# A change to a kernel

A Trainium2 kernel in raw Bass. Each change is traced through the code before it is run; then its result is given, and at the end why.

## The inputs

From the reference program:

~~~python
kernel_name = 'mk_seq_postln_d1_jaxref_r8_343fdb'
_drawn_inputs = setup_inputs
def setup_inputs(seed: int=0):
    np.random.seed(seed)
    _w = jnp.asarray
    def _L0_attn_setup():
        import jax, jax.numpy as jnp
        import numpy as np
        NUM_HEADS = 16
        HIDDEN = 128
        HEAD_DIM = HIDDEN // NUM_HEADS
        B, L = (2, 256)
        key = jax.random.key(seed)
        ks = jax.random.split(key, 5)
        scale = 1.0 / np.sqrt(HIDDEN)
        return {'x': jax.random.normal(ks[0], (B, L, HIDDEN), dtype=jnp.float32), 'Wq': jax.random.normal(ks[1], (HIDDEN, HIDDEN), dtype=jnp.float32) * scale, 'Wk': jax.random.normal(ks[2], (HIDDEN, HIDDEN), dtype=jnp.float32) * scale, 'Wv': jax.random.normal(ks[3], (HIDDEN, HIDDEN), dtype=jnp.float32) * scale, 'Wo': jax.random.normal(ks[4], (HIDDEN, HIDDEN), dtype=jnp.float32) * scale}
    _L0_attn_in = _L0_attn_setup()
    def _L0_ffn_setup():
        import jax, jax.numpy as jnp
        import numpy as np
        B, L, D = (2, 128, 128)
        HID, E, K = (256, 8, 2)
        key = jax.random.key(seed)
        ks = jax.random.split(key, 4)
        std = 0.02
        return {'x': jax.random.normal(ks[0], (B, L, D), dtype=jnp.float32), 'router_scale': jnp.ones((D,), dtype=jnp.float32), 'router_w': jax.random.normal(ks[1], (D, E), dtype=jnp.float32) * std, 'gating_w': jax.random.normal(ks[2], (E, 2, HID, D), dtype=jnp.float32) * std, 'linear_w': jax.random.normal(ks[3], (E, HID, D), dtype=jnp.float32) * std, 'per_expert_scale': jnp.ones((E,), dtype=jnp.float32)}
    _L0_ffn_in = _L0_ffn_setup()
    _d = {'L0_attn_x': _L0_attn_in['x'], 'L0_attn_Wq': _L0_attn_in['Wq'], 'L0_attn_Wk': _L0_attn_in['Wk'], 'L0_attn_Wv': _L0_attn_in['Wv'], 'L0_attn_Wo': _L0_attn_in['Wo'], 'L0_ffn_router_scale': _L0_ffn_in['router_scale'], 'L0_ffn_router_w': _L0_ffn_in['router_w'], 'L0_ffn_gating_w': _L0_ffn_in['gating_w'], 'L0_ffn_linear_w': _L0_ffn_in['linear_w'], 'L0_ffn_per_expert_scale': _L0_ffn_in['per_expert_scale']}
    _x0 = _d['L0_attn_x']
    _d['L0_attn_x'] = jax.random.normal(jax.random.fold_in(jax.random.key(seed), 1), (1, 2048, 128), dtype=_x0.dtype)
    del _x0
    return _d
def setup_inputs(seed=0):
    import zlib
    import numpy as np
    out = dict(_drawn_inputs(seed))
    spreads = {'L0_ffn_router_scale': (1.0, 0.6), 'L0_ffn_per_expert_scale': (1.0, 0.6)}
    factors = {'L0_attn_Wq': 3.459,
     'L0_ffn_router_w': 8.0,
     'L0_ffn_gating_w': 8.0,
     'L0_ffn_linear_w': 8.0}
    for name, (base, spread) in spreads.items():
        noise = np.random.default_rng([zlib.crc32(name.encode()), seed]).standard_normal(out[name].shape)
        drawn = base * np.exp(spread * noise) if base else spread * noise
        out[name] = jnp.asarray(drawn.astype(out[name].dtype))
    for name, factor in factors.items():
        out[name] = (out[name] * factor).astype(out[name].dtype)
    return out
~~~

## The kernel

This version passes the check below. Parts that the changes do not touch are left out, as marked.

~~~python
from contextlib import ExitStack
import concourse.bass as bass
from concourse import mybir
from concourse.alu_op_type import AluOpType as ALU
F32 = mybir.dt.float32
F32R = mybir.dt.float32r
BF16 = mybir.dt.bfloat16
I32 = mybir.dt.int32
U32 = mybir.dt.uint32
ACT = mybir.ActivationFunctionType
AX = mybir.AxisListType
P = 128
D = 128
T = 2048
CHUNKS = T // P
GROUP = 4
GROUPS = CHUNKS // GROUP
PAIR = 2
PAIRS = CHUNKS // PAIR
# ... lines 20 to 23 left out
H, HD = 16, 8
HE = HD + 1
KV = H * HE * HD
HEADS = [(0, 6), (6, 12), (12, 16)]
E, K, HID = 8, 2, 256
HB = HID // P
REGION = T + P
SPARE = E * REGION
BUFS = 16
FULL = T * K // P
TILES = FULL + E - 1
QUOTA = [0]
for _chunks in (8, 12):
    QUOTA.append((_chunks * P * K - E * (P - 1) + P - 1) // P)
QUOTA.append(TILES)
PHASES = len(QUOTA) - 1
EARLY = 2
MOST = max(b - a for a, b in zip(QUOTA, QUOTA[1:]))
CUM0 = 4
# ... lines 43 to 49 left out
for _name, _n in (("tri", P), ("stri", P), ("ident", P), ("ones", P), ("centre", D + E), ("block", H * HE), ("desc", GROUP * E),
                  ("tok", CHUNKS * K), ("ebase", E), ("tile", MOST), ("row", MOST), ("euler", GROUP), ("half", 2 * GROUP), ("pad", PADS)):
# ... lines 52 to 54 left out
class Steps:
    def __init__(self, eng, sem):
        self.eng, self.sem, self.base, self.n = eng, sem, 0, 0
    def start(self, base):
        self.base, self.n = base, 0
    def ready(self, last=0):
        self.eng.wait_ge(self.sem, self.base + self.n - last)
    def did(self, ins):
        ins.then_inc(self.sem, 1)
        self.n += 1
    def chain(self, ins):
        self.did(ins)
        self.ready()
def build(nc, xT, wqkv, wo, rw, rscale, pes, gate_w, lin_w, consts, out):
    zbuf = nc.dram_tensor("zbuf", (SPARE + NSPARE * P, ROW), F32, kind="Internal").ap()
    both = nc.dram_tensor("both", (K * T + PADS * P, D), F32, kind="Internal").ap()
    with ExitStack() as ctx:
# ... lines 72 to 75 left out
        def sem(name):
            return ctx.enter_context(nc.semaphore(name))
        C = sb("C", [P, NCONST])
# ... lines 79 to 90 left out
        xTs = sb("xTs", [P, CHUNKS, P])
# ... lines 92 to 94 left out
        v1 = sb("v1", [P, 2 * GROUP, H * HE])
        kv = sb("kv", [P, GROUP, KV])
        prod = sb("prod", [P, KV])
        num = sb("num", [P, H * HE])
        den = sb("den", [P, H])
        rden = sb("rden", [P, H])
# ... lines 101 to 103 left out
        state_m = sb("state_m", [P, 2, H * HE])
        pads = sb("pads", [P, PADS, ROW])
        zero = sb("zero", [P, H * HE])
        y = sb("y", [P, 2 * GROUP, D + E])
        junk = sb("junk", [P, D])
        rows = sb("rows", [P, CHUNKS, K, ROW])
        ssq = sb("ssq", [P, CHUNKS])
        vare = sb("vare", [P, GROUPS, 2, GROUP])
        root = sb("root", [P, GROUPS, 2, GROUP])
        R = {n: sb("r_" + n, [P, GROUP, E]) for n in ("eq1", "key1", "rest", "eq2", "key2")}
        R1 = {n: sb("r_" + n, [P, GROUP]) for n in ("m1", "k1", "m2", "k2", "gap", "dlog", "elog", "esum")}
        ind = sb("ind", [P, GROUP * E], BF16)
        stri_b = sb("stri_b", [P, P], BF16)
# ... lines 117 to 119 left out
        pe12 = sb("pe12", [P, K, GROUP, E])
        pe_of = sb("pe_of", [P, K, GROUP])
        w12 = sb("w12", [P, K, GROUP])
        base = sb("base", [P, E])
        base2 = sb("base2", [P, E])
        pos12 = sb("pos12", [P, K, GROUP, E])
        slot = sb("slot", [P, GROUPS, K, GROUP], I32)
        cnt_i = sb("cnt_i", [P, E], I32)
        nt_i = sb("nt_i", [P, E], I32)
        nt_s = sb("nt_s", [P, E], I32)
        cum = [sb(f"cum{i}", [P, CUM0 + E]) for i in range(4)]
        mcum = sb("mcum", [P, E + 1])
        taken = sb("taken", [P, E])
        done_rows = sb("done_rows", [P, PHASES + 1, E + 1])
        moved = sb("moved", [P, E])
        skip0 = sb("skip0", [P, E])
        skip = sb("skip", [P, E])
        past = sb("past", [1, MOST, E])
        pskip = sb("pskip", [1, MOST, E])
        te_f = sb("te_f", [1, MOST])
        tr_f = sb("tr_f", [1, MOST])
        tile_e = sb("tile_e", [1, TILES], I32)
# ... lines 142 to 148 left out
        pl = sb("pl", [P, CHUNKS, K, D])
        s1, s2, res = pl[:, :, 0], pl[:, :, 1], pl[:, :, 0]
        fstat = sb("fstat", [P, CHUNKS, 6])
        fmv = sb("fmv", [P, CHUNKS, 2])
        fvar = sb("fvar", [P, CHUNKS])
        frs = sb("frs", [P, CHUNKS])
        fshift = sb("fshift", [P, CHUNKS])
        B = [bank(f"bank{i}", [P, 512]) for i in range(8)]
        qkv_ps = B[0]
        pre_ps = B[2:5]
        state_ps = B[5][:, 0:H * HE]
        qT_ps = B[1][:, 0:P]
# ... lines 161 to 167 stand in the diff
        c_loaded = sem("c_loaded")
        wr_loaded = sem("wr_loaded")
        wg_loaded = [sem(f"wg_loaded{i}") for i in range(GROUP)]
        wl_loaded = sem("wl_loaded")
        xT_loaded = [sem(f"xT_loaded{j}") for j in range(GROUP + 2)]
        set_up = sem("set_up")
        zero_done = sem("zero_done")
        pool_set_up = sem("pool_set_up")
        state_zero = sem("state_zero")
        qkv_done = sem("qkv_done")
        act_in = sem("act_in")
# ... lines 179 to 199 left out
        ssq_done = sem("ssq_done")
        vare_done = sem("vare_done")
        esum_done = sem("esum_done")
# ... lines 203 to 206 left out
        elog_done = sem("elog_done")
        ind_done = sem("ind_done")
        rank_done = sem("rank_done")
        rank_used = sem("rank_used")
        route_done = sem("route_done")
        wr0_loaded = sem("wr0_loaded")
        scattered = [sem(f"scattered{g}") for g in range(GROUPS)]
# ... lines 214 to 225 left out
        yp_done = sem("yp_done")
        yout_done = sem("yout_done")
# ... lines 228 to 235 left out
        fvar_done = sem("fvar_done")
        frs_done = sem("frs_done")
        fshift_done = sem("fshift_done")
        res_done = sem("res_done")
        res_v_done = sem("res_v_done")
        stored = sem("stored")
# ... lines 242 to 247 stand in the diff
            return rows[:, c, 0, 0:D]
        def total_of(g):
            c = slice(PAIR * g, PAIR * g + PAIR)
            return sum_ps[g].rearrange("p (c d) -> p c d", d=D) if g in PE_PAIRS else s2[:, c, :]
        def exists(g, m):
            return not isinstance(g, int) or 0 <= GROUP * g + m < CHUNKS
        def groups(eng, step, start=lambda g: None):
            for m in range(-3, 6):
                step(0, m, None)
            for g in range(1, GROUPS - 1):
# ... lines 258 to 260 left out
            start(GROUPS - 1)
            for m in range(2, 6):
                step(GROUPS - 1, m, m - 2)
        def at(k):
            return slice(k, k + 1) if isinstance(k, int) else bass.ds(k, 1)
        def after(eng, signal, count):
            if not (isinstance(count, int) and count <= 0):
                eng.wait_ge(signal, count)
        def logits_of(g):
            c = GROUP * (g % 2)
            return y[:, c:c + GROUP, D:D + E]
# ... lines 272 to 278 stand in the diff
                    if first <= k - lag < TILES:
                        stage(k - lag, (k - lag) % BUFS)
        block = ctx.enter_context(nc.Block())
        @block.sync
        def _(sp):
            sp.dma_start(w_qkv[:, :], wqkv).then_inc(w_loaded, 16)
# ... lines 285 to 295 left out
            for i in range(GROUP):
# ... lines 297 to 299 left out
                if i == 0:
                    load(GROUP + 1, 2 * GROUP, CHUNKS)
# ... lines 302 to 320 left out
            def fetch_phase(p):
                ahead = range(QUOTA[p], QUOTA[p] + (8 if p == 0 else 0))
# ... lines 323 to 325 left out
                if p == PHASES - 1:
# ... lines 327 to 331 left out
                for k in range(ahead.stop, QUOTA[p + 1]):
# ... lines 333 to 355 left out
        def _(pool):
# ... lines 357 to 363 left out
            def outer(g, m):
                n, s = GROUP * g + m, m % GROUP
                pool.wait_ge(phi_done, n + 1)
                pool.wait_ge(act_in, 3 * (n + 1))
                after(pool, pre_done, 3 * (n - GROUP + 1))
                a = v1[:, n % (2 * GROUP), :].rearrange("p (h e) -> p h e", e=HE).unsqueeze(3).to_broadcast([P, H, HE, HD])
                b = qk[:, s, D:2 * D].rearrange("p (h d) -> p h d", d=HD).unsqueeze(2).to_broadcast([P, H, HE, HD])
                pool.tensor_tensor(kv[:, s, :].rearrange("p (h e d) -> p h e d", e=HE, d=HD), a, b,
                                   ALU.mult).then_inc(kv_done, 1)
# ... lines 373 to 376 left out
            def scatter(g, part=range(GROUP)):
                pool.wait_ge(route_done, g + 1)
                for j in part:
                    if is_last(g) and j >= GROUP // 2:
# ... lines 381 to 387 left out
            def step(g, m, route):
                n = GROUP * g + m + 2
                if n < CHUNKS - 1:
                    outer(g, m + 2)
                if n == CHUNKS - 1:
                    scatter(1, (1,))
                if m == GROUP + 1 and not is_last(g):
# ... lines 395 to 406 left out
            for g in range(GROUPS):
                for m in range(2, 6):
                    step(g, m, None)
            last = GROUPS - 1
            scatter(last - 1)
            roots(last)
            pool.wait_ge(dlog_done, GROUPS)
            pool.tensor_tensor(R1["elog"][:, :], const("euler"), R1["dlog"][:, :], ALU.pow).then_inc(elog_done, 1)
            def place(k):
                b = k % BUFS
                pool.wait_ge(yout_done, k + 1)
# ... lines 418 to 429 left out
            def add(g):
                c = slice(PAIR * g, PAIR * g + PAIR)
                pool.wait_ge(pl_loaded[g], 16)
                pool.tensor_tensor(s1[:, c, :], pl[:, c, 0, :], pl[:, c, 1, :], ALU.add).then_inc(s1_done, 1)
            for g in range(PAIRS + 2):
                if g in POOL_PAIRS:
                    add(g)
# ... lines 437 to 439 left out
        def _(pe):
            def project(g, m):
                n = GROUP * g + m
                pe.wait_ge(xT_loaded[n if n < GROUP else GROUP + (n >= 2 * GROUP)], 16)
                after(pe, act_in, 3 * n)
                pe.matmul(qkv_ps[:, 0:3 * D], xTs[:, n, :], w_qkv[:, :], start=True, stop=True)\
                  .then_inc(qkv_done, 1)
            def prefix(g, m):
                n, s = GROUP * g + m, m % GROUP
                pe.wait_ge(phi_done, n + 1)
                if n == 0:
                    pe.wait_ge(c_loaded, 16)
                after(pe, qT_done, n)
                pe.transpose(qT_ps, qk[:, s, 0:D], const("ident")).then_inc(qTp_done, 1)
                pe.wait_ge(kv_done, n + 1)
                for b, (h0, h1) in enumerate(HEADS):
                    after(pe, pre_used, 3 * (n - 1) + b + 1 if not isinstance(g, int) or n else 0)
                    c0, c1 = h0 * HE * HD, h1 * HE * HD
                    pe.matmul(pre_ps[b][:, 0:c1 - c0], const("tri"), kv[:, s, c0:c1], start=True, stop=True)\
                      .then_inc(pre_done, 1)
            def state(g, m):
                n, s = GROUP * g + m, m % GROUP
                pe.wait_ge(state_used, n + 1)
                pe.matmul(state_ps, qk[:, s, D:2 * D], v1[:, n % (2 * GROUP), :], start=False, stop=False,
                          skip_group_check=True).then_inc(state_done, 1)
            def inter(g, m):
                n = GROUP * g + m
                pe.wait_ge(qT_done, n + 1)
                after(pe, o_done, n)
                pe.matmul(inter_ps, qT[:, m % 2, :], state_m[:, m % 2, :], start=True, stop=True)\
                  .then_inc(inter_done, 1)
            def turn_o(g, m):
                n = GROUP * g + m
                pe.wait_ge(o_done, n + 1)
                after(pe, y_used, n)
                after(pe, ssq_done, n)
# ... lines 476 to 489 left out
                pe.matmul(fold_ps, w_on[:, :], const("centre"), start=True, stop=True).then_inc(folded, 1)
            def ranks(g):
                pe.wait_ge(ind_done, g + 1)
                if g == 0:
                    pe.wait_ge(set_up, 3)
                else:
# ... lines 496 to 503 stand in the diff
                n = GROUP * E
                pe.matmul(to[:, 0:n], stri_b[:, :], ind[:, :], start=False, stop=False)
                for by in range(1, GROUP + 1):
                    mm = pe.matmul(to[:, by * E:], ones_b[:, :], ind[:, 0:n + E - by * E], start=False,
                                   stop=by == GROUP)
                mm.then_inc(rank_done, 1)
            def clear_state():
                pe.matmul(state_ps, zero[:, 0:P], zero[:, :], start=True, stop=False, skip_group_check=True)\
                  .then_inc(state_zero, 1)
            def keep_warm(n, to=B[6]):
                for _ in range(n):
                    pe.matmul(to[:, 0:H * HE], zero[:, 0:P], zero[:, :], start=True, stop=True)
            last = GROUPS - 1
            expert = [pe.alloc_register(f"expert{b}") for b in range(4)]
            def look_up(k):
                if k in QUOTA:
                    pe.wait_ge(table_done, QUOTA.index(k) + 1)
                pe.reg_load(expert[k % 4], tile_e[0:1, at(k)])
            def expert_of(k):
                return pe.snap(expert[k % 4], min_val=0, max_val=E - 1)
            def turn_in(k, b):
                pe.wait_ge(zin_loaded[b], 16 * (k // BUFS + 1))
                if k < EARLY:
                    after(pe, zinT_done, k)
                elif k == EARLY:
                    pe.wait_ge(pre_used, 3 * CHUNKS)
                pe.transpose(zinT_ps(k), zin[:, b, 0:D], const("ident")).then_inc(zinTp_done, 1)
            def gates(k, b):
                e = expert_of(k)
                w = w_g[:, bass.ds(e, 1), :].rearrange("p e h -> p (e h)")
                pe.wait_ge(zinT_done, max(k + 1, EARLY))
                if k < EARLY:
                    pe.wait_ge(qT_done, CHUNKS)
                after(pe, act_done, k - 1)
                pe.matmul(gate_ps[b % 2][:, :], zinT[:, b % 2, :], w, start=True, stop=True).then_inc(gate_done, 1)
                if k + 1 < TILES:
                    look_up(k + 1)
            def output(k, b):
                e = expert_of(k)
# ... lines 543 to 551 stand in the diff
                mm.then_inc(yp_done, 1)
            def turn_act(k, b):
                pe.wait_ge(act_done, k + 1)
                for h in range(HB):
                    mm = pe.transpose(actT_ps[b % 2][:, h * P:(h + 1) * P], act[:, b % 2, h * P:(h + 1) * P],
                                      const("ident"))
                mm.then_inc(actTp_done, 1)
# ... lines 559 to 561 left out
            def step(g, m, route):
                if isinstance(g, int) and g == 0 and m < 2:
                    if m < 0:
                        project(g, m + 3)
# ... lines 566 to 569 left out
                    if m == 0:
                        prefix(0, 0)
                        project(g, m + 3)
                        fold_router()
                    if m == 1:
                        state(0, 0)
                        inter(0, 0)
# ... lines 577 to 593 stand in the diff
                    pe.wait_ge(rank_used, last)
                    pe.wait_ge(act_in, 3 * CHUNKS)
                    turn_in(0, 0)
                if is_last(g) and m == GROUP + 1:
                    gates(0, 0)
                    gates(1, 1)
                    turn_in(2, 2)
                if exists(g, m - 2):
                    turn_o(g, m - 2)
                if exists(g, m - 1):
                    if not (is_last(g) and m == GROUP):
                        state(g, m - 1)
                    inter(g, m - 1)
                if route == 0:
                    ranks(g - 1)
                if is_last(g) and m == GROUP:
                    turn_in(1, 1)
                if exists(g, m - 2):
                    put_out(g, m - 2)
                if is_last(g) and m < GROUP:
                    keep_warm(4, B[1])
                if is_last(g) and m == GROUP:
# ... lines 616 to 621 left out
            pe.wait_ge(yout_done, TILES)
# ... lines 623 to 626 left out
            keep_warm(16, B[4])
# ... lines 628 to 633 left out
        def _(ac):
            def inputs(g, m):
                n = GROUP * g + m
                ac.wait_ge(qkv_done, n + 1)
                after(ac, phi_done, n - 1)
                ac.activation(eqk[:, m % 2, :], qkv_ps[:, 0:2 * D], ACT.Exp).then_inc(act_in, 1)
                ac.activation(rqk[:, m % 2, :], qkv_ps[:, 0:2 * D], ACT.Relu).then_inc(act_in, 1)
                after(ac, state_done, n - 2 * GROUP + 1)
                after(ac, kv_done, n - 2 * GROUP + 1)
                ac.activation(v1[:, n % (2 * GROUP), :].rearrange("p (h e) -> p h e", e=HE)[:, :, 0:HD],
                              qkv_ps[:, 2 * D:3 * D].rearrange("p (h d) -> p h d", d=HD),
                              ACT.Copy).then_inc(act_in, 1)
            def copy_qT(g, m):
                n = GROUP * g + m
                ac.wait_ge(qTp_done, n + 1)
                after(ac, inter_done, n - 1)
                ac.copy(qT[:, m % 2, :], qT_ps).then_inc(qT_done, 1)
            def copy_oT(g, m):
                n = GROUP * g + m
                ac.wait_ge(oTp_done, n + 1)
                after(ac, y_done, n - 1)
                ac.copy(oT[:, m % 2, :], oT_ps).then_inc(oT_done, 1)
            def copy_y(g, m):
                n = GROUP * g + m
                ac.wait_ge(y_done, n + 1)
                after(ac, z_done, n - 2 * GROUP + 1)
                after(ac, ind_done, n // GROUP - 1)
                ac.copy(y[:, n % (2 * GROUP), :], y_ps).then_inc(y_used, 1)
                after(ac, ssq_done, n)
                ac.activation(junk[:, :], y_ps[:, 0:D], ACT.Square,
                              accum_out=ssq[:, n:n + 1]).then_inc(ssq_done, 1)
            def variances(g):
                c = slice(GROUP * g, GROUP * g + GROUP)
                ac.wait_ge(ssq_done, GROUP * g + GROUP)
# ... lines 668 to 670 left out
            def normalise(g, chunks=range(GROUP)):
                ac.wait_ge(root_done, g + 1)
                for i in chunks:
                    c = GROUP * g + i
                    ac.activation(rows[:, c, :, 0:D],
                                  y[:, c % (2 * GROUP), 0:D].unsqueeze(1).to_broadcast([P, K, D]), ACT.Copy,
                                  scale=root[:, g, 0, i:i + 1]).then_inc(z_done, 1)
# ... lines 678 to 684 left out
            def exp_logits(g):
                ac.wait_ge(dlog_done, g + 1)
                ac.activation(R1["elog"][:, :], R1["dlog"][:, :], ACT.Exp).then_inc(elog_done, 1)
                ac.wait_ge(elog_done, g + 1)
                ac.activation(R1["esum"][:, :], R1["elog"][:, :], ACT.Copy, bias=1.0).then_inc(esum_done, 1)
# ... lines 690 to 693 left out
            def cast_constants():
                ac.wait_ge(c_loaded, 16)
                ac.copy(stri_b[:, :], const("stri")).then_inc(set_up, 1)
# ... lines 697 to 699 left out
            last = GROUPS - 1
            def copy_zinT(k, b):
                ac.wait_ge(zinTp_done, k + 1)
                after(ac, gate_done, k - 1)
# ... lines 704 to 711 left out
            def step(g, m, route):
                if is_last(g) and m == GROUP - 1:
# ... lines 714 to 716 left out
                if exists(g, m + 3):
# ... lines 718 to 726 left out
                if exists(g, m - 1) and not (g == 0 and m == 1):
                    copy_qT(g, m - 1)
                if is_last(g) and m == GROUP:
                    copy_zinT(0, 0)
                if is_last(g) and m == GROUP + 1:
                    gelu_gate(0, 0)
                    gelu_gate(1, 1)
                    copy_zinT(2, 2)
                if exists(g, m - 2):
# ... lines 736 to 746 stand in the diff
            def beside(k, b):
                if 3 <= k < 3 + GROUP // 2:
                    normalise(last, (k - 3,))
            tiles(ac, (0, EARLY + 1, copy_zinT), (1, EARLY, gelu_gate), (2, 0, copy_actT), (0, 0, beside))
            for b in range(BUFS):
                ac.wait_ge(placed[b], 16 * ((TILES - b + BUFS - 1) // BUFS))
# ... lines 753 to 758 left out
                ac.wait_ge(fshift_done, g + 1)
                ac.wait_ge(frs_done, g + 1)
                for j in range(PAIR):
                    i = PAIR * g + j
                    ac.activation(res[:, i, :], total_of(g)[:, j, :], ACT.Identity, bias=fshift[:, i:i + 1],
                                  scale=frs[:, i:i + 1]).then_inc(res_done, 1)
# ... lines 765 to 774 stand in the diff
                               const("tok").rearrange("p (c r) -> p c r", r=K)).then_inc(set_up, 1)
                st.did(ve.tensor_copy(base[:, :], const("ebase")))
            def heads(t, n=H):
                return t.rearrange("p (h e) -> p h e", e=HE)
            def features(g, m):
                n, s = GROUP * g + m, m % GROUP
                ve.wait_ge(act_in, 3 * n + 2)
                after(ve, state_done, n - GROUP + 1)
                after(ve, kv_done, n - GROUP + 1)
                ve.scalar_tensor_tensor(out=qk[:, s, :], in0=eqk[:, m % 2, :], scalar=1.0, in1=rqk[:, m % 2, :],
                                        op0=ALU.min, op1=ALU.add).then_inc(phi_done, 1)
            def mask_state(g, m):
                n = GROUP * g + m
                if isinstance(g, int) and n < 1:
                    ve.wait_ge(state_zero, 1)
                else:
                    ve.wait_ge(state_done, n)
                after(ve, inter_done, n - 1)
                if n == 0:
                    ve.wait_ge(c_loaded, 16)
                ve.tensor_tensor(state_m[:, m % 2, :], state_ps, const("block"), ALU.mult).then_inc(state_used, 1)
            def attend(g, m, between):
                n, s = GROUP * g + m, m % GROUP
                q = qk[:, s, 0:D].rearrange("p (h d) -> p h d", d=HD)
                if exists(g, m + 3) and n:
                    features(g, m + 3)
                for b, (h0, h1) in enumerate(HEADS):
                    ve.wait_ge(pre_done, 3 * n + b + 1)
                    if b == 0:
                        after(ve, summed, n)
                    nh = h1 - h0
                    cols = nh * HE * HD
                    ve.tensor_tensor(
                        prod[:, h0 * HE * HD:h1 * HE * HD].rearrange("p (h e d) -> p h e d", e=HE, d=HD),
                        pre_ps[b][:, 0:cols].rearrange("p (h e d) -> p h e d", e=HE, d=HD),
                        q[:, h0:h1, :].unsqueeze(2).to_broadcast([P, nh, HE, HD]), ALU.mult).then_inc(pre_used, 1)
                    between(b)
                ve.wait_ge(pre_used, 3 * (n + 1))
                after(ve, inter_used, n)
                ve.tensor_reduce(num[:, :], prod[:, :].rearrange("p (c d) -> p c d", d=HD), AX.X,
                                 ALU.add).then_inc(summed, 1)
# ... lines 816 to 818 left out
                if exists(g, m + 1):
# ... lines 820 to 823 left out
                after(ve, o_done, n)
                ve.tensor_tensor(inter_ps, inter_ps, num[:, :], ALU.add).then_inc(inter_used, 1)
# ... lines 826 to 832 left out
                ve.wait_ge(rden_done, n + 1)
                after(ve, oTp_done, n - 1)
                ve.tensor_tensor(o[:, m % 2, :].rearrange("p (h d) -> p h d", d=HD), heads(inter_ps)[:, :, 0:HD],
                                 rden[:, :].unsqueeze(2).to_broadcast([P, H, HD]), ALU.mult).then_inc(o_done, 1)
                between(8)
            def by_token(t):
# ... lines 839 to 854 stand in the diff
            def copy(out, a, last=0):
                st.ready(last)
                st.did(ve.tensor_copy(out, a))
            desc = const("desc").rearrange("p (c e) -> p c e", e=E)
            A = {n: t[:, :, :] for n, t in R.items()} | {n: t[:, :] for n, t in R1.items()}
            def cols(g):
                return slice(GROUP * g, GROUP * g + GROUP)
            def choose(g, i):
                logit = logits_of(g)
                if i == 3:
                    ve.wait_ge(y_used, GROUP * g + GROUP)
                    reduce(A["m1"], logit, ALU.max)
                if i == 4:
                    tt(A["eq1"], logit, by_token(A["m1"]), ALU.is_equal)
                    tt(A["key1"], A["eq1"], desc, ALU.mult)
                if i == 5:
                    reduce(A["k1"], A["key1"], ALU.max)
                    tt(A["ind1"], desc, by_token(A["k1"]), ALU.is_equal)
                if i == 6:
                    st.ready()
                    st.did(ve.scalar_tensor_tensor(out=A["rest"], in0=A["ind1"], scalar=BELOW, in1=logit,
                                                   op0=ALU.mult, op1=ALU.add))
                    reduce(A["m2"], A["rest"], ALU.max)
                if i == 7:
                    tt(A["eq2"], A["rest"], by_token(A["m2"]), ALU.is_equal)
                    tt(A["key2"], A["eq2"], desc, ALU.mult)
                if i == 8:
                    reduce(A["k2"], A["key2"], ALU.max)
                    tt(A["ind2"], desc, by_token(A["k2"]), ALU.is_equal)
                    tt(A["gap"], A["m2"], A["m1"], ALU.subtract, last=1)
                    st.ready(1)
                    ve.tensor_tensor(ind[:, :].rearrange("p (c e) -> p c e", e=E), A["ind1"], A["ind2"],
                                     ALU.add).then_inc(ind_done, 1)
            def scale_gap(g):
                st.ready()
                ve.wait_ge(root_done, g + 1)
                ve.tensor_tensor(A["dlog"], A["gap"], root[:, g, 1], ALU.mult).then_inc(dlog_done, 1)
            def weigh_and_place(g, i):
                if i == 3:
                    ve.wait_ge(rank_done, g + 1)
                    ve.wait_ge(ind_done, g + 1)
                    tt(pos12[:, :, :, :],
                       by_rank(rank_ps[g][:, 0:GROUP * E].rearrange("p (c e) -> p c e", e=E)), ind12[:, :, :, :],
                       ALU.mult, last=1)
# ... lines 899 to 926 stand in the diff
                                     root[:, g, 0, i:i + 1], None, ALU.mult).then_inc(v_z_done, 1)
            def table(p, i):
                n = QUOTA[p + 1] - QUOTA[p]
                a, b = CONST["tile"]
                num_t = C[0:1, a:a + n]
                a, b = CONST["row"]
                num_r = C[0:1, a:a + n]
# ... lines 934 to 971 stand in the diff
            def activate(k, b):
                ve.wait_ge(gelu_done, k + 1)
                ve.scalar_tensor_tensor(out=act[:, b % 2, :], in0=gelu[:, b % 2, :], scalar=zin[:, b, D:D + 1],
                                        in1=gate_ps[b % 2][:, HID:2 * HID], op0=ALU.mult, op1=ALU.mult)\
                  .then_inc(act_done, 1)
            def take(k, b):
                ve.wait_ge(yp_done, k + 1)
                ve.tensor_copy(yout[:, b, :], yout_ps(k)).then_inc(yout_done, 1)
            def step(g, m, route):
                def between(i):
# ... lines 982 to 988 stand in the diff
                        table(0, i - 3)
                if exists(g, m - 1):
                    attend(g, m - 1, between)
                else:
                    if exists(g, m + 2):
                        features(g, m + 2)
                    if isinstance(g, int) and g == 0 and m == -2:
                        set_up_routing()
                    if isinstance(g, int) and g == 0 and m == 0:
                        mask_state(0, 0)
                    if is_last(g):
                        activate(0, 0)
                        activate(1, 1)
                        table(1, 0)
# ... lines 1003 to 1026 stand in the diff
            ve.wait_ge(z_done, CHUNKS - GROUP // 2)
            def total(g):
                c = slice(PAIR * g, PAIR * g + PAIR)
                if g in POOL_PAIRS:
                    ve.wait_ge(s1_done, POOL_PAIRS.index(g) + 1)
                else:
                    ve.wait_ge(pl_loaded[g], 16)
                    ve.tensor_tensor(s1[:, c, :], pl[:, c, 0, :], pl[:, c, 1, :], ALU.add).then_inc(s1v_done, 1)
                    ve.wait_ge(s1v_done, sum(h not in PE_PAIRS + POOL_PAIRS for h in range(g + 1)))
                ve.tensor_tensor(s2[:, c, :], s1[:, c, :], z_of(c), ALU.add).then_inc(s2_done, 1)
# ... lines 1037 to 1047 left out
            def variances(g):
                c = slice(PAIR * g, PAIR * g + PAIR)
                ve.wait_ge(fmv_done, PAIR * (g + 1))
                ve.tensor_scalar(fvar[:, c], fmv[:, c, 1], LN_EPS, None, ALU.add).then_inc(fvar_done, 1)
            def shifts(g):
                c = slice(PAIR * g, PAIR * g + PAIR)
                ve.wait_ge(frs_done, g + 1)
                ve.scalar_tensor_tensor(out=fshift[:, c], in0=fmv[:, c, 0], scalar=-1.0, in1=frs[:, c],
                                        op0=ALU.mult, op1=ALU.mult).then_inc(fshift_done, 1)
# ... lines 1057 to 1068 left out
            for j in range(PAIR):
                i = PAIR * V_PAIR + j
                ve.tensor_scalar(res[:, i, :], total_of(V_PAIR)[:, j, :], frs[:, i:i + 1], fshift[:, i:i + 1],
                                 ALU.mult, ALU.add).then_inc(res_v_done, 1)
def constants():
# ... lines 1074 to 1084 left out
    put("block", (i[:, None] // HD) == (np.arange(H * HE)[None, :] // HE))
    put("desc", np.tile(E - np.arange(E), GROUP)[None, :])
    put("tok", K * i[:, None] + (K * P * np.arange(CHUNKS)[:, None] + np.arange(K)[None, :]).reshape(1, -1))
    put("ebase", (np.arange(E) * REGION)[None, :])
# ... lines 1089 to 1119 left out
~~~

## The check

Each version is built for the chip and then run in the instruction-level simulator with its race detector on. The run must end, and the outputs must be finite and agree with the reference within bounds. A version can fail by a data race, a semaphore race, a deadlock, NaN or inf, wrong values, a read of memory that it has not written, or a refusal by the build. The simulator fills memory that was never written with NaN and refuses most reads of bytes that still belong to an earlier tile.

## Change 1, to the kernel above

~~~diff
--- before.py
+++ after.py
@@ -161,7 +161,7 @@
         inter_ps = B[6][:, 0:H * HE]
         y_ps, oT_ps = B[7][:, 0:D + E], B[7][:, 256:256 + P]
         fold_ps = B[7][:, 0:D + E]
-        rank_ps = [B[7 if g == GROUPS - 1 else 0][:, 3 * D:3 * D + (GROUP + 1) * E] for g in range(GROUPS)]
+        rank_ps = [B[7 if g == GROUPS - 1 else 5][:, 3 * D:3 * D + (GROUP + 1) * E] for g in range(GROUPS)]
         sum_ps = {g: B[i][:, 0:PAIR * D] for i, g in zip(SUM_BANKS, PE_PAIRS)}
         gate_ps, actT_ps = B[0:2], B[4:6]
         w_loaded = sem("w_loaded")
@@ -242,6 +242,7 @@
         pads_done = sem("pads_done")
         scatter_go = sem("scatter_go")
         dve_steps = sem("dve_steps")
+        table_steps = sem("table_steps")
         def is_last(g):
             return isinstance(g, int) and g == GROUPS - 1
         def z_of(c):
@@ -272,7 +273,7 @@
         def zinT_ps(k):
             return B[0 if k < EARLY else 2 + k % 2][:, 0:P]
         def yout_ps(k):
-            return B[6 + (k % 2 if k >= QUOTA[-2] else 0)][:, 0:D]
+            return B[7 - k % 2][:, 0:D]
         def tiles(eng, *stages):
             for k in range(TILES + max(lag for lag, _, _ in stages)):
                 for lag, first, stage in stages:
@@ -496,8 +497,6 @@
                     pe.wait_ge(rank_used, g)
                 if is_last(g):
                     pe.wait_ge(ssq_done, CHUNKS)
-                else:
-                    pe.wait_ge(act_in, 3 * min(CHUNKS, GROUP * (g + 1) + GROUP + 2))
                 to = rank_ps[g]
                 pe.matmul(to, const("ones")[0:1, :],
                           base[0:1, :].unsqueeze(1).to_broadcast([1, GROUP + 1, E]), start=True, stop=False)
@@ -543,9 +542,11 @@
                 if k == 1:
                     ranks(last)
                 pe.wait_ge(actT_done, k + 1)
-                if k == QUOTA[-2]:
+                if k == 0:
+                    pe.wait_ge(ssq_done, CHUNKS)
+                if k == 2:
                     pe.wait_ge(rank_used, GROUPS)
-                after(pe, yout_done, k if k <= QUOTA[-2] else k - 1)
+                after(pe, yout_done, k - 1)
                 for h in range(HB):
                     mm = pe.matmul(yout_ps(k), actT[:, b % 2, h, :],
                                    w_l[:, bass.ds(e * (HB * D) + h * D, D)], start=(h == 0), stop=(h == HB - 1))
@@ -577,17 +578,10 @@
                         project(g, m + 3)
                         fold_output()
                     return
-                if route == 1:
-                    if exists(g, m - 1):
-                        prefix(g, m - 1)
-                    pe.wait_ge(rank_used, g)
-                    if exists(g, m + 3):
-                        project(g, m + 3)
-                else:
-                    if exists(g, m + 3):
-                        project(g, m + 3)
-                    if exists(g, m - 1):
-                        prefix(g, m - 1)
+                if exists(g, m + 3):
+                    project(g, m + 3)
+                if exists(g, m - 1):
+                    prefix(g, m - 1)
                 if isinstance(g, int) and g == 0 and m == 2:
                     pe.wait_ge(fold_used, 2)
                 if is_last(g) and m == GROUP:
@@ -736,11 +730,13 @@
                     copy_oT(g, m - 2)
                 if is_last(g) and m == GROUP:
                     copy_zinT(1, 1)
+                if exists(g, m - 2):
+                    copy_y(g, m - 2)
                 if route == 0:
                     exp_logits(g - 1)
-                    normalise(g - 1)
-                if exists(g, m - 2):
-                    copy_y(g, m - 2)
+                    normalise(g - 1, range(2))
+                if route == 1:
+                    normalise(g - 1, range(2, GROUP))
                 if m == GROUP + 1:
                     variances(g)
             groups(ac, step)
@@ -765,10 +761,11 @@
         @block.vector
         def _(ve):
             st = Steps(ve, dve_steps)
+            tb = Steps(ve, table_steps)
             ve.memset(zero[:, :], 0.0).then_inc(zero_done, 1)
             for c in cum:
-                st.did(ve.memset(c[:, :], 0.0))
-            st.did(ve.memset(done_rows[:, :, :], 0.0))
+                tb.did(ve.memset(c[:, :], 0.0))
+            tb.did(ve.memset(done_rows[:, :, :], 0.0))
             def set_up_routing():
                 ve.wait_ge(c_loaded, 16)
                 ve.tensor_copy(rows[:, :, :, D + 1].bitcast(I32),
@@ -839,16 +836,16 @@
                 return t.unsqueeze(2).to_broadcast([P, GROUP, E])
             def by_rank(t):
                 return t.unsqueeze(1).to_broadcast([P, K, GROUP, E])
-            def tt(out, a, b, op, last=0):
-                st.ready(last)
-                st.did(ve.tensor_tensor(out, a, b, op))
-            def ts(out, a, s1, s2, op0, op1=None, last=0):
-                st.ready(last)
-                st.did(ve.tensor_scalar(out, a, s1, s2, op0) if op1 is None else
+            def tt(out, a, b, op, last=0, by=st):
+                by.ready(last)
+                by.did(ve.tensor_tensor(out, a, b, op))
+            def ts(out, a, s1, s2, op0, op1=None, last=0, by=st):
+                by.ready(last)
+                by.did(ve.tensor_scalar(out, a, s1, s2, op0) if op1 is None else
                        ve.tensor_scalar(out, a, s1, s2, op0, op1))
-            def reduce(out, a, op, last=0):
-                st.ready(last)
-                st.did(ve.tensor_reduce(out, a, AX.X, op))
+            def reduce(out, a, op, last=0, by=st):
+                by.ready(last)
+                by.did(ve.tensor_reduce(out, a, AX.X, op))
             def inverse(out, a, last=0):
                 st.ready(last)
                 st.did(ve.reciprocal(out, a))
@@ -899,28 +896,28 @@
                     st.ready()
                     ve.tensor_copy((base2 if is_last(g) else base)[:, :], rank_ps[g][:, GROUP * E:]).then_inc(rank_used, 1)
                 if i == 4:
-                    ve.wait_ge(elog_done, g + 1)
-                    if is_last(g):
-                        ts(A["esum"], A["elog"], 1.0, None, ALU.add)
-                    else:
-                        ve.wait_ge(esum_done, g + 1)
                     tt(pe12[:, :, :, :], pes_b[:, :].unsqueeze(1).unsqueeze(1).to_broadcast([P, K, GROUP, E]),
                        ind12[:, :, :, :], ALU.mult, last=1)
                 if i == 5:
+                    reduce(pe_of[:, :, :], pe12[:, :, :, :], ALU.add)
+                if i == 6:
+                    ve.wait_ge(elog_done, g + 1)
+                    if is_last(g):
+                        ts(A["esum"], A["elog"], 1.0, None, ALU.add, last=1)
+                    else:
+                        ve.wait_ge(esum_done, g + 1)
                     inverse(w12[:, 0], A["esum"], last=0 if is_last(g) else 1)
-                    reduce(pe_of[:, :, :], pe12[:, :, :, :], ALU.add, last=1)
-                if i == 6:
-                    tt(w12[:, 1], w12[:, 0], A["elog"], ALU.mult, last=1)
                 if i == 7:
+                    tt(w12[:, 1], w12[:, 0], A["elog"], ALU.mult)
                     tt(rows[:, cols(g), :, D].rearrange("p c r -> p r c"), w12[:, :, :], pe_of[:, :, :], ALU.mult)
                 if i == 8:
                     st.ready()
                     ve.tensor_reduce(slot[:, g], pos12[:, :, :, :], AX.X, ALU.max).then_inc(route_done, 1)
             behind = range(GROUP // 2, GROUP)
-            def normalise_behind():
+            def normalise_behind(i):
                 g = GROUPS - 1
                 ve.wait_ge(root_done, GROUPS)
-                for i in behind:
+                if i in behind:
                     c = GROUP * g + i
                     ve.tensor_scalar(rows[:, c, :, 0:D],
                                      y[:, c % (2 * GROUP), 0:D].unsqueeze(1).to_broadcast([P, K, D]),
@@ -934,38 +931,38 @@
                 mine = slice(QUOTA[p], QUOTA[p + 1])
                 top = cum[3][:, CUM0:]
                 if i == 0:
-                    st.ready()
-                    st.did(ve.scalar_tensor_tensor(out=nt_i[:, :], in0=(base2 if p == PHASES - 1 else base)[:, :],
+                    tb.ready()
+                    tb.did(ve.scalar_tensor_tensor(out=nt_i[:, :], in0=(base2 if p == PHASES - 1 else base)[:, :],
                                                    scalar=float(P - 1 if p == PHASES - 1 else 0), in1=const("ebase"),
                                                    op0=ALU.add, op1=ALU.subtract))
-                    tt(moved[:, :], done_rows[:, p, 1:], done_rows[:, p, 0:E], ALU.subtract, last=1)
-                    ts(nt_s[:, :], nt_i[:, :], P.bit_length() - 1, None, ALU.arith_shift_right, last=1)
+                    tt(moved[:, :], done_rows[:, p, 1:], done_rows[:, p, 0:E], ALU.subtract, last=1, by=tb)
+                    ts(nt_s[:, :], nt_i[:, :], P.bit_length() - 1, None, ALU.arith_shift_right, last=1, by=tb)
                 if i == 1:
-                    st.ready()
-                    st.did(ve.scalar_tensor_tensor(out=cum[0][:, CUM0:], in0=done_rows[:, p, 0:E], scalar=-1.0 / P,
+                    tb.ready()
+                    tb.did(ve.scalar_tensor_tensor(out=cum[0][:, CUM0:], in0=done_rows[:, p, 0:E], scalar=-1.0 / P,
                                                    in1=nt_s[:, :], op0=ALU.mult, op1=ALU.add))
-                    ts(skip0[:, :], cum[0][:, CUM0:], float(-P), float(REGION), ALU.mult, ALU.add)
-                    tt(cum[1][:, CUM0:], cum[0][:, CUM0:], cum[0][:, CUM0 - 1:-1], ALU.add, last=1)
+                    ts(skip0[:, :], cum[0][:, CUM0:], float(-P), float(REGION), ALU.mult, ALU.add, by=tb)
+                    tt(cum[1][:, CUM0:], cum[0][:, CUM0:], cum[0][:, CUM0 - 1:-1], ALU.add, last=1, by=tb)
                 if i == 2:
-                    tt(skip[:, :], skip0[:, :], moved[:, :], ALU.add, last=1)
-                    tt(cum[2][:, CUM0:], cum[1][:, CUM0:], cum[1][:, CUM0 - 2:-2], ALU.add, last=1)
-                    tt(cum[3][:, CUM0:], cum[2][:, CUM0:], cum[2][:, CUM0 - 4:-4], ALU.add)
+                    tt(skip[:, :], skip0[:, :], moved[:, :], ALU.add, last=1, by=tb)
+                    tt(cum[2][:, CUM0:], cum[1][:, CUM0:], cum[1][:, CUM0 - 2:-2], ALU.add, last=1, by=tb)
+                    tt(cum[3][:, CUM0:], cum[2][:, CUM0:], cum[2][:, CUM0 - 4:-4], ALU.add, by=tb)
                 if i == 3:
                     tt(past[:, 0:n, :], top[0:1, :].unsqueeze(1).to_broadcast([1, n, E]),
-                       num_t.unsqueeze(2).to_broadcast([1, n, E]), ALU.is_le)
-                    ts(mcum[:, :], cum[3][:, CUM0 - 1:], float(n), None, ALU.min, last=1)
+                       num_t.unsqueeze(2).to_broadcast([1, n, E]), ALU.is_le, by=tb)
+                    ts(mcum[:, :], cum[3][:, CUM0 - 1:], float(n), None, ALU.min, last=1, by=tb)
                 if i == 4:
                     tt(pskip[:, 0:n, :], past[:, 0:n, :], skip[0:1, :].unsqueeze(1).to_broadcast([1, n, E]),
-                       ALU.mult, last=1)
-                    tt(taken[:, :], mcum[:, 1:], mcum[:, 0:E], ALU.subtract, last=1)
-                    reduce(te_f[:, 0:n], past[:, 0:n, :], ALU.add, last=2)
+                       ALU.mult, last=1, by=tb)
+                    tt(taken[:, :], mcum[:, 1:], mcum[:, 0:E], ALU.subtract, last=1, by=tb)
+                    reduce(te_f[:, 0:n], past[:, 0:n, :], ALU.add, last=2, by=tb)
                 if i == 5:
-                    reduce(tr_f[:, 0:n], pskip[:, 0:n, :], ALU.add, last=2)
-                    ts(tile_e[:, mine], te_f[:, 0:n], float(E - 1), None, ALU.min, last=1)
-                    st.ready(2)
-                    st.did(ve.scalar_tensor_tensor(out=done_rows[:, p + 1, 0:E], in0=taken[:, :], scalar=float(P),
+                    reduce(tr_f[:, 0:n], pskip[:, 0:n, :], ALU.add, last=2, by=tb)
+                    ts(tile_e[:, mine], te_f[:, 0:n], float(E - 1), None, ALU.min, last=1, by=tb)
+                    tb.ready(2)
+                    tb.did(ve.scalar_tensor_tensor(out=done_rows[:, p + 1, 0:E], in0=taken[:, :], scalar=float(P),
                                                    in1=done_rows[:, p, 0:E], op0=ALU.mult, op1=ALU.add))
-                    st.ready(1)
+                    tb.ready(1)
                     ve.scalar_tensor_tensor(out=tile_r[:, mine], in0=num_r, scalar=done_rows[0:1, p, 0:1],
                                             in1=tr_f[:, 0:n], op0=ALU.add, op1=ALU.add).then_inc(table_done, 1)
             last = GROUPS - 1
@@ -982,7 +979,7 @@
                     if m == GROUP + 1:
                         choose(g, i)
                     if route == 0:
-                        if i == 0:
+                        if i == 3:
                             scale_gap(g - 1)
                         weigh_and_place(g - 1, i)
                     if route == 1 and g == GROUPS // 2 and i >= 3:
@@ -1003,24 +1000,27 @@
                         table(1, 1)
                         for i in range(3, 6):
                             choose(last, i)
+                            table(1, i - 1)
             groups(ve, step)
             def beside(k, b):
                 if k == 3:
-                    for i in range(6, 9):
-                        choose(last, i)
+                    choose(last, 6)
+                    table(1, 5)
+                    choose(last, 7)
+                    choose(last, 8)
                     scale_gap(last)
                 if k == 4:
-                    for i in range(3, 9):
+                    weigh_and_place(last, 3)
+                    normalise_behind(2)
+                    for i in range(4, 7):
                         weigh_and_place(last, i)
+                    normalise_behind(3)
+                    weigh_and_place(last, 7)
+                    weigh_and_place(last, 8)
                 if k == 5:
-                    for i in range(2, 6):
-                        table(1, i)
                     ve.wait_ge(rank_used, GROUPS)
                     ve.tensor_copy(cnt_i[:, :], base2[:, :]).then_inc(cnt_done, 1)
-                if k == 6:
-                    normalise_behind()
-                if 7 <= k < 13 and k % 2 == 1:
-                    table(2, k - 7)
+                if 6 <= k < 12:
                     table(2, k - 6)
             tiles(ve, (1, EARLY, activate), (0, 0, beside), (3, 0, take))
             ve.wait_ge(v_z_done, GROUP // 2)
~~~

### Trace

1. The hunks, in order.
   - `rank_ps` for groups before the last moves from bank 0 to bank 5, columns 384 to 423.
   - A new semaphore `table_steps` appears.
   - `yout_ps(k)` becomes `B[7 - k % 2]`.
   - `ranks` loses the `act_in` wait for early groups.
   - `output` gains `ssq_done` at k=0 and `rank_used` at k=2, and waits for `yout_done` k-1.
   - PE `step` loses the route 1 ordering and its `rank_used` wait.
   - ACT runs `copy_y` before `exp_logits`, and `normalise` is split over routes 0 and 1.
   - VectorE gets the counter `tb`, used by the `cum` and `done_rows` memsets and by `table`; `tt`, `ts` and `reduce` take `by`.
   - `weigh_and_place` steps 4 to 7 are rearranged.
   - `normalise_behind` takes an index.
   - `scale_gap` moves to i=3, and the `table`, `choose` and `beside` schedules interleave.

2. Bank 5's other tenant is `state_ps = B[5][:, 0:H * HE]`, columns 0 to 143. Rank columns are 3*D = 384 to 384+5*8 = 424. The bytes are disjoint, 576 bytes against 1536 to 1696, inside one 2 KiB bank. Bytes alone do not collide; the bank's written bits still have to be checked.

3. How does the state accumulate? `clear_state` issues one matmul with `start=True, stop=False`. Each `state(g, m)` then issues `start=False, stop=False, skip_group_check=True`. So the running sum over 16 chunks lives in bank 5 and depends on the bits of columns 0 to 143 staying set. No printed line reseeds it, and `mask_state` only reads it.

4. What does `ranks` do to those bits? Its first matmul is `pe.matmul(to, const("ones")[0:1, :], ..., start=True, stop=False)`. The output has 128 partitions, so all four quadrants are written. The Trainium skill's PSUM page states that a `first_mm` matmul clears the bits of the whole 2 KiB bank on every quadrant written, whichever columns it writes, and that a later matmul without the flag overwrites where the bit is clear. The state's bits are therefore cleared while its data stays.

5. By hand for g=1, route 0, m=2. PE runs `state(1, 1)`, chunk 5, so `state_ps` holds the sum of chunks 0 to 5. Next come `inter(1, 1)` and `ranks(0)`, which clears bank 5. `mask_state` for chunk 6 still reads the right sum, because data survives. `state(1, 2)` for chunk 6 finds clear bits and stores only chunk 6's product. `mask_state` for chunk 7 then reads chunk 6 alone instead of chunks 0 to 6.

   The middle trip, g=2, repeats this at `ranks(1)`, and g=3 at `ranks(2)`: from chunk 11 the state holds chunk 10 onwards, and from chunk 15 chunk 14 alone. `ranks(3)` uses bank 7 and is harmless here.

6. Was bank 0 safe before for this reason? There `qkv_ps` is rewritten by single matmuls with `start=True, stop=True`, and nothing accumulates across them. So the earlier home had no bits to lose; bank 5 does.

7. Do the lost terms matter to the result? `inter` multiplies the q features by `state_m`, and `num` is added in `inter_ps`. Features come from min(exp,1)+relu, so they are positive and every earlier chunk contributes at comparable size to numerator and denominator. Dropping six of seven chunks changes `o` grossly, then the router's choices and the output. All numbers stay finite, since the denominator keeps its in-chunk positive terms.

8. Bank 5 access overlap. `mask_state(n+1)` waits `state_done` and `inter_done`, not `rank_done`. In `attend`, `weigh_and_place(g-1, 3)` waits `rank_done`. Whether that call precedes the mask is in left-out lines around the `exists(g, m + 1)` branch. If it does, both directions are ordered by the VectorE queue and `state_used`. Not decided here.

9. Bank 7 in the tail. `yout_ps(0)` is bank 7, and `take(0)` reads it in VectorE's trip k=3, after `choose(last, 8)` has signalled `ind_done` and `scale_gap` has issued. `ranks(last)`, called in `output` at k=1, waits `ind_done`, `rank_used` and `ssq_done`, and writes bank 7 columns 384 to 423. Is there a `yout_done` wait between? `after(pe, yout_done, k - 1)` at k=1 is a count of 0, and it stands after `ranks`. So a PE write and a VectorE read of one bank, at disjoint columns, are unordered. Before, `take(0)` read bank 6. This is a possible bank conflict, dependent on timing, and later than step 5.

10. Other bank 7 users: `output(0)` waits `ssq_done` for 16, which covers ACT's reads of `y_ps`. `output(2)` waits `rank_used` 4, issued after the `pos12` read, and `yout_done` 1, so it is covered. `output(3)` in bank 6 waits `yout_done` 2, which covers `take(1)`.

11. Removed waits. The old `act_in` wait and route 1's `rank_used` protected bank 0, where ranks no longer live. One side effect: `table(0, 0)` at g=2, route 1 reads `base`, copied under `rank_used` in the preceding step, and only `tb.ready()` precedes it. `tb` does not count that copy. The `st` waits of later instructions fall between, on the same VectorE queue, so the copy is covered, though no wait names it.

12. Counters: five memsets use `tb.did`, and `table(0, 0)` starts with `tb.ready()` for 5, so the zeros are seen. For table 1, steps 0 and 1 run first, then 2, 3 and 4 beside `choose`, then 5 at k=3; table 2 runs k=6 to 11, steps 0 to 5. Order is kept, and both counters are bumped by VectorE alone.

13. Weights: i=5 writes `pe_of` after `pe12`. At i=6 non-last, `inverse` waits `esum_done`, and at i=7 both multiplies use full `st.ready()`. ACT's `copy_y` before `exp_logits` waits on `y_done`, which needs an `o` from the earlier attend; VectorE asks for `esum_done` only at i=6, so no cycle shows.

14. Ranking. The clearing of the state's written bits happens on every schedule at `ranks(0)` to `ranks(2)`, raises no error, and gives finite wrong sums. The bank 7 overlap is possible and would be a race. The forecast is that the outputs disagree with the reference.

Verdict before the run: it gives wrong values (chance of passing: 4 in 100).

### Result

The version failed with a data race.

~~~text
PsumBankConflict: PSUM bank conflict (core 0): PE WRITE(bank7) and the earlier DVE READ(bank7) both use PSUM bank 7, partitions 0-31, and nothing orders them: the earlier instruction is DVE instruction #288 and engine PE is only synchronized with DVE instructions through #286.
Prior Instruction I-4111 : DVE TensorCopy wait:S[yp_done]>=1 out=[dt.float32@yout_set:[[2048, 128], [1, 128]]] in=[dt.float32@bank7_set:[[512, 128], [1, 128]]]  update:S[yout_done]++1
Current Instruction I-1433 :  PE Matmult wait:S[ssq_done]>=16 out=[dt.float32@bank7_set+384:[[512, 128], [1, 40]]] in=[dt.float32@base_set:[[8, 1], [0, 5], [1, 8]], dt.float32@C_set+384:[[935, 1], [1, 128]]] start_tensor_calc=True stop_tensor_calc=False tile_size=(32, 128) tile_position=(0, 0) 
~~~

## Trying a fix

Step 9: I-4111 (DVE #288) is `take(0)`'s bank 7 read, I-1433 the first matmul of `ranks(last)`; PE is synchronized only through #286. PE needs `yout_done` 1. Steps 3 to 5 also hold: with their `start=True` the early ranks must leave bank 5. Bank 6 accumulates nothing and needs only `rank_done` before `inter_ps` is used.

~~~diff
--- before.py
+++ after.py
@@ -162,5 +162,5 @@
         y_ps, oT_ps = B[7][:, 0:D + E], B[7][:, 256:256 + P]
         fold_ps = B[7][:, 0:D + E]
-        rank_ps = [B[7 if g == GROUPS - 1 else 5][:, 3 * D:3 * D + (GROUP + 1) * E] for g in range(GROUPS)]
+        rank_ps = [B[7 if g == GROUPS - 1 else 6][:, 3 * D:3 * D + (GROUP + 1) * E] for g in range(GROUPS)]
         sum_ps = {g: B[i][:, 0:PAIR * D] for i, g in zip(SUM_BANKS, PE_PAIRS)}
         gate_ps, actT_ps = B[0:2], B[4:6]
@@ -541,4 +541,5 @@
                 e = expert_of(k)
                 if k == 1:
+                    pe.wait_ge(yout_done, 1)
                     ranks(last)
                 pe.wait_ge(actT_done, k + 1)
@@ -820,4 +821,5 @@
                 ve.wait_ge(summed, n + 1)
                 after(ve, o_done, n)
+                after(ve, rank_done, (n - 1) // GROUP)
                 ve.tensor_tensor(inter_ps, inter_ps, num[:, :], ALU.add).then_inc(inter_used, 1)
                 between(5)
~~~

`take(0)` now precedes `ranks(last)`. In bank 6, `turn_o` has waited for the previous `o_done`, the new `rank_done` wait keeps VectorE off `inter_ps` until the ranks land, and the next `inter` waits for `o_done`. The state's bits survive. `take(0)` sits behind `scale_gap(last)`, which needs nothing from `output(1)`, so no cycle shows. The risk is a left-out bank 6 access or another fault hidden behind the first. Chance of passing: 77 in 100.

The patched version passed the check.

The run confirms that the patched version orders the accesses and that its outputs agree; none of the three hunks was tested alone, and the patched version was not run on a chip. The patch cures the fault, giving up bank 5 and any overlap of `take(0)` with `ranks(last)`. "Bank 6 accumulates nothing" is false: `ranks` and `output` accumulate there, but no group is open when `ranks` starts. "Needs nothing from `output(1)`" rested on left-out `roots` lines. `take(0)` also sits behind `activate(2)`, and the order of PE's tile calls is left out too. That `weigh_and_place(g, 3)` has read bank 6 before the `o_done` that releases the next `inter` rests on left-out lines of `attend` as well.

## Why change 1 failed

The rule comes from the Trainium skill's PSUM page: a TensorE write and a VectorE read in one bank and quadrant collide even at disjoint columns. A chip would raise `PSUM_COLLISION`, with mostly wrong data read, whenever the two overlap in time. Before the change `take(0)` read bank 6 while the last ranks used bank 7, so this pair never shared a bank.

The trace in hindsight. Step 14 went wrong. Step 9 had the very pair, with the missing wait, yet called it "a possible bank conflict, dependent on timing, and later than step 5", and step 14 ranked wrong values first.

The unchecked assumption was that a fault earlier in the program is reported earlier. Here the clearing of the state's written bits raises no error, as step 14 itself says, so it could show only when outputs are compared after the run. The race detector asks whether waits order two accesses, not whether they overlap, and stops the run. The lines quoted in step 9 settle this: `ind_done` precedes `take(0)` on VectorE, and `after(pe, yout_done, k - 1)` is empty at k=1.

Steps 3 to 5 describe a second fault by the PSUM page's rule; its wrong values were never seen in a run. The patched version lacks it, because the early ranks leave bank 5 for bank 6, where `inter` starts afresh for every chunk.

Step 7's "comparable size" was not shown by any printed number. Two small slips change nothing here. Step 3 counts 16 chunks, but PE's `step` skips `state` when `is_last(g) and m == GROUP`, so 15 chunks are added. Step 2 names `state_ps` as bank 5's other tenant and omits `actT_ps` from `B[4:6]`, which uses bank 5 in the tail.

To carry over. When a change moves a PSUM output into a bank that another PE call also writes, check that, wherever the two touch a common quadrant, waits order the output's reader against that call, not only against the next output; an unordered pair that the race detector sees is reported before any silent wrong sum.
